# A change to a kernel

A Trainium2 kernel in raw Bass. Each change is traced through the code before it is run; then its result is given, and at the end why.

## The inputs

The reference program's inputs, by name, type and shape:

~~~text
x: float32 [2, 64, 64, 256]
L0_conv_Wq: float32 [256, 256]
L0_conv_Wk: float32 [256, 256]
L0_conv_Wv1: float32 [256, 256]
L0_conv_Wv2: float32 [256, 256]
L0_conv_Wo: float32 [256, 256]
L0_conv_ln_agg_g: float32 [256]
L0_conv_ln_agg_b: float32 [256]
L0_conv_W1: float32 [256, 512]
L0_conv_b1: float32 [512]
L0_conv_W2: float32 [512, 256]
L0_conv_b2: float32 [256]
L0_conv_ln_out_g: float32 [256]
L0_conv_ln_out_b: float32 [256]
L1_conv_mh_in_w: float32 [1160, 256]
L1_conv_mh_conv_w: float32 [640, 1, 4]
L1_conv_mh_conv_b: float32 [640]
L1_conv_mh_dt_bias: float32 [8]
L1_conv_mh_A_log: float32 [8]
L1_conv_mh_D: float32 [8]
L1_conv_mh_norm_w: float32 [512]
L1_conv_mh_out_w: float32 [256, 512]
L1_conv_mv_in_w: float32 [1160, 256]
L1_conv_mv_conv_w: float32 [640, 1, 4]
L1_conv_mv_conv_b: float32 [640]
L1_conv_mv_dt_bias: float32 [8]
L1_conv_mv_A_log: float32 [8]
L1_conv_mv_D: float32 [8]
L1_conv_mv_norm_w: float32 [512]
L1_conv_mv_out_w: float32 [256, 512]
L1_conv_fc_w: float32 [256, 1024]
L1_conv_fc_b: float32 [256]
~~~

## The kernel

This version passes the check below. Parts that the changes do not touch are left out, as marked.

~~~python
from contextlib import ExitStack
import concourse.bass as bass
from concourse import mybir
F32 = mybir.dt.float32
F32R = mybir.dt.float32r
ALU = mybir.AluOpType
ACT = mybir.ActivationFunctionType
AX_X = mybir.AxisListType.X
P = 128
BANK = 512
B, N, E = 2, 64, 256
H = 8
DK = E // H
PAIRS = H // 2
TOK = B * N * N
KT = E // P
F = 2 * E
FT = F // P
STRIPS = 4
STRIP_D = DK // STRIPS
SPLIT = (("hi", "hi"), ("lo", "hi"), ("hi", "lo"))
EPS = 1e-5
SCALE = DK ** -0.5
# ... lines 24 to 32 left out
L = 64
CHUNK = 512
TT = CHUNK // P
SEQS = CHUNK // L
NCHUNK = TOK // CHUNK
A_LOG_MAX = 80.0
def need(eng, sem, value):
    if isinstance(value, int) and value <= 0:
        return
    eng.wait_ge(sem, value)
def need_apart(eng, passed, *waits):
    for sem, value in waits:
        need(eng, sem, value)
    eng.sem_inc(passed, 1)
class Tools:
    def __init__(self, nc, ctx, tag):
        self.nc, self.ctx, self.tag = nc, ctx, tag
    def sb(self, name, shape, dt=F32):
        return self.ctx.enter_context(self.nc.sbuf_tensor(f"{self.tag}_{name}", shape, dt))
    def banks(self, n=8):
        return [self.ctx.enter_context(self.nc.psum_tensor(f"{self.tag}_bank{i}", [P, BANK], F32)) for i in range(n)]
    def sem(self, name):
        return self.nc.alloc_semaphore(name=f"{self.tag}_{name}")
class Chain:
    def __init__(self, eng, sem, base=0):
        self.eng, self.sem, self.base, self.n = eng, sem, base, 0
# ... lines 59 to 63 left out
    def wait(self):
        self.eng.wait_ge(self.sem, self.value())
# ... lines 66 to 73 left out
def block_attention(nc, x, W, qk_dram, v_dram, out_dram):
    NB = 3
    WB = 8
    EB = 4
    DD = 22
# ... lines 79 to 92 stand in the diff
        sb, sem = t_.sb, t_.sem
        bank = t_.banks(NB)
        X_ = [ctx.enter_context(nc.psum_tensor(f"att_x{u}", [P, BANK], F32)) for u in range(2)]
# ... lines 96 to 102 stand in the diff
        with early:
            e_ = Tools(nc, early, "att")
            wqk = e_.sb("wqk", [P, 2, KT, E])
            wqk_ = {n: e_.sb(f"wqk_{n}", [P, 2, KT, E], F32R) for n in ("hi", "lo")}
            qk = [e_.sb(f"qk{u}", [P, 4, CHUNK]) for u in range(2)]
        att = [sb("att0", [P, B * N, N])]
# ... lines 109 to 115 stand in the diff
            xT = {n: [e_.sb(f"xT{u}_{n}", [P, KT, CHUNK], F32R) for u in range(2)] for n in ("hi", "lo")}
        att.append(sb("att1", [P, B * N, N]))
        av = [sb(f"av{u}", [P, 2, DK, N]) for u in range(2)]
        ev = [sb(f"ev{u}", [P, EB, BANK]) for u in range(2)]
# ... lines 120 to 126 stand in the diff
        summed = sem("summed")
        exped, inverted, normed = sem("exped"), sem("inverted"), sem("normed")
        turned, t_copied, t_by_dve = sem("turned"), sem("t_copied"), sem("t_by_dve")
        qk_w_loaded, v_w_loaded, w_split = sem("qk_w_loaded"), sem("v_w_loaded"), sem("w_split")
        x_loaded = [sem(f"x_loaded{u}") for u in range(NX)]
# ... lines 132 to 138 stand in the diff
        o_copied, o_stored = sem("o_copied"), [sem(f"o_stored{u}") for u in range(2)]
        v1_dram = v_dram.rearrange("(b i l) (v r h d) -> v r b h l i d", b=B, i=N, v=2, r=PAIRS, h=2)[0]
        v2_dram = v_dram.rearrange("(b l j) (v r h d) -> v r b h l j d", b=B, l=N, v=2, r=PAIRS, h=2)[1]
# ... lines 142 to 144 left out
        T_ = [[X_[0][:, :], X_[1][:, :]], part[1:3]]
        Q_ = [b[:, :] for b in bank] + part
        x_rows = x.rearrange("(g t p) c -> g p t c", t=TT, p=P)
        qk_out = qk_dram.rearrange("(m p) t -> p m t", p=P)
        v_out = v_dram.rearrange("(g t p) c -> g p t c", t=TT, p=P)
# ... lines 150 to 155 left out
        NC = PAIRS * B
# ... lines 157 to 162 left out
        INVERT_AT = {exp_step[k * JK + JK - 1] + 2: k for k in range(NK)}
# ... lines 164 to 169 stand in the diff
                if u < 2 * XN:
                    need(sp, transposed, 2 * (u - NX) + 2)
                    sp.dma_start(xin[u % NX][:, :, :], x_rows[u % XN]).then_inc(x_loaded[u % NX], 16)
            def load_q(n):
                need(sp, scored, n * NG)
                for b in range(B):
                    sp.dma_start(q[b * 64:(b + 1) * 64, :],
                                 qk_dram[n * 64:(n + 1) * 64, b * N * N:(b + 1) * N * N]).then_inc(q_loaded, 16)
# ... lines 178 to 189 stand in the diff
            def load_v1(c, half):
                for h2 in range(2):
                    sp.dma_start(v1[half][h2 * N:(h2 + 1) * N, :, :],
                                 v1_dram[c // 2, c % 2, h2][:, half * (N // 2):(half + 1) * (N // 2)])\
                        .then_inc(v1_loaded[half], 16)
            def store(c, e):
                pr, b = c // 2, c % 2
                sp.wait_ge(o_copied, c * N + (e + 1) * EB)
                rows = out_dram[pr * 2 * DK:(pr + 1) * 2 * DK, b * N * N + e * EB * N:b * N * N + (e + 1) * EB * N]
# ... lines 199 to 201 left out
            load_x(0)
            for m, name in enumerate(("Wq", "Wk")):
                sp.dma_start(wqk[:, m], W[name].rearrange("(k p) n -> p k n", p=P)).then_inc(qk_w_loaded, 16)
            load_x(1)
            for m, name in enumerate(("Wv1", "Wv2")):
# ... lines 207 to 213 stand in the diff
            load_k(0, 0)
            load_k(0, 1)
# ... lines 216 to 243 stand in the diff
                    sp.wait_ge(v2_in_sb, c + 1)
# ... lines 245 to 253 stand in the diff
                        load_v1(c + 1, 0 if e == 7 else 1)
                    if c % 2 == 0 and n + 1 < PAIRS and e == 9:
                        load_q(n + 1)
                        load_k(n + 1, 0)
                        load_k(n + 1, 1)
            for u in range(2):
                sp.wait_ge(o_stored[u], 16 * STRIP_D * (B * PAIRS * N // EB // 2))
        PIECES = [(lo, min(lo + BANK // N, DD)) for lo in range(0, DD, BANK // N)]
        NP = len(PIECES)
        def product(eng, t, v2, d0, d1):
            a = att[t // STEPS % 2][:, t % STEPS * 2:t % STEPS * 2 + 2, :]
            return eng.tensor_tensor(av[t % 2][:, :, d0:d1, :], a.unsqueeze(2).broadcast_to((P, 2, d1 - d0, N)),
                                     v2.unsqueeze(1).broadcast_to((P, 2, d1 - d0, N)), ALU.mult)
        def wait_for_att(eng, t):
            if t == 0:
                eng.wait_ge(t_by_dve, N // JB // 2)
                eng.wait_ge(v_done, XN * TT)
            if t % STEPS == 0:
# ... lines 272 to 279 stand in the diff
            def norm(n, k):
                pool.wait_ge(inverted, n * NK + k + 1)
                v = raw[:, k * JK:(k + 1) * JK, :, :]
                pool.tensor_tensor(v, v, rinv[:, k * JK:(k + 1) * JK, :].unsqueeze(3).broadcast_to((P, JK, 2, N)),
                                   ALU.mult).then_inc(normed, 1)
            for t in range(XN):
                for e in range(2):
                    pool.wait_ge(qk_by[e], 2 * t + 2)
                pool.dma_start(qk_out[:, :, t * CHUNK:(t + 1) * CHUNK], qk[t % 2][:, :, :]).then_inc(qk_stored[t % 2], 16)
            for v in range(XN):
                if v in SUM_BESIDE:
# ... lines 291 to 297 stand in the diff
                wait_for_att(pool, t)
# ... lines 299 to 301 left out
                product(pool, t, v2sb[c % 2][:, :, :], DD, DK).then_inc(av_by_pool, 1)
                if n < PAIRS and m in NORM_AT:
                    norm(n, NORM_AT[m])
        @block.vector
        def _(dve):
            def least_of(n, k):
                if k == 0:
                    dve.wait_ge(s_copied, (n + 1) * NG)
                dve.tensor_reduce(least[:, k * JK:(k + 1) * JK, :], raw[:, k * JK:(k + 1) * JK, :, :], AX_X, ALU.min)\
                    .then_inc(least_found, 1)
            def invert(n, k):
                js = slice(k * JK, (k + 1) * JK)
                dve.wait_ge(exped, n * NK + k + 1)
                if n == 0 or k >= SUMS_BY_ACT:
                    dve.tensor_reduce(rsum[:, js, :], raw[:, js, :, :], AX_X, ALU.add).then_inc(summed, 1)
                    dve.wait_ge(summed, k + 1 if n == 0 else NK + (n - 1) * (NK - SUMS_BY_ACT) + k - SUMS_BY_ACT + 1)
                dve.reciprocal(rinv[:, js, :], rsum[:, js, :]).then_inc(inverted, 1)
            def copy_att(n, g):
                dve.wait_ge(turned, n * (N // JB) + g + 1)
                dve.tensor_copy(att[n % 2][:, :, g * JB:(g + 1) * JB],
                                X_[g % 2][:, :].rearrange("p (j m) -> p m j", j=JB)).then_inc(t_by_dve, 1)
            def split_w(n):
                src, loaded, parts = ((wqk[:, :, :, :], qk_w_loaded, wqk_),
                                      (wv[:, :, :, :].rearrange("p k v n -> p k (v n)"), v_w_loaded, wv_))[n]
                hi, lo = (parts[h][:] for h in ("hi", "lo"))
                dve.wait_ge(loaded, 32)
                dve.tensor_copy(hi, src).then_inc(w_split, 1)
                dve.wait_ge(w_split, 2 * n + 1)
                dve.tensor_tensor(lo, src, hi, ALU.subtract).then_inc(w_split, 1)
            def xT_lo(u):
                if u < 2 * XN:
                    for k in range(KT):
                        dve.wait_ge(xT_hi_ready, 2 * u + k + 1)
                        dve.tensor_tensor(xT["lo"][u % 2][:, k, :], T_[u // XN][k], xT["hi"][u % 2][:, k, :],
                                          ALU.subtract).then_inc(xT_lo_ready, 1)
            def evict_qk(t, m):
                if m == 1:
                    need(dve, qk_stored[t % 2], t // 2 * 16)
                dve.wait_ge(qk_done, 4 * t + m + 1)
# ... lines 341 to 349 stand in the diff
                evict_qk(t, 1)
# ... lines 351 to 367 left out
            for t in range(PAIRS * STEPS):
# ... lines 369 to 372 left out
                if first or last:
                    for i, (lo, hi) in enumerate(PIECES):
                        if first:
                            dve.wait_ge(v2_in_ps, NP * c + i + 1)
                        ins = product(dve, t, v2d[:, lo:hi], lo, hi)
# ... lines 378 to 382 left out
                if n < PAIRS and m in LEAST_AT:
                    least_of(n, LEAST_AT[m])
                if n < PAIRS and m in INVERT_AT:
                    invert(n, INVERT_AT[m])
        @block.tensor
        def _(pe):
            pe.wait_ge(ident_set, 2)
            qv = q[:, :].rearrange("p (i l) -> p l i", l=N)
            def scores(n, g):
                c = g * LB // KL
# ... lines 393 to 399 stand in the diff
                    pe.wait_ge(t_copied, att_copied(n - 1) + g - 1)
                else:
# ... lines 402 to 410 stand in the diff
                    pe.wait_ge(normed, n * NK + g // 2 + 1)
                if g >= 2:
                    pe.wait_ge(*((t_copied, t_by_dve)[g % 2], g // 2) if n == 0 else (t_copied, att_copied(n - 1) + g - 1))
                for j in range(JB):
                    mm = pe.transpose(X_[g % 2][:, j * P:(j + 1) * P],
                                      raw[:, g * JB + j].rearrange("p h l -> p (h l)"), ident[:, :])
                mm.then_inc(turned, 1)
            def row(c, i):
# ... lines 419 to 421 left out
                need(pe, o_copied, r - NB + 1)
                for s in range(STRIPS):
# ... lines 424 to 427 left out
                    mm = pe.matmul(bank[r % NB][s * M:(s + 1) * M, :], w[i // WB % 2][:, i % WB, s, :],
                                   av[r // 2 % 2][:, i % 2, s * STRIP_D:(s + 1) * STRIP_D, :], start=True, stop=True)
                mm.then_inc(i_done, 1)
            def turn_x(u):
                if u < 2 * XN:
                    pe.wait_ge(x_loaded[u % NX], u // NX * 16 + 16)
# ... lines 434 to 438 left out
                    for k in range(KT):
                        for tile in range(TT):
                            mm = pe.transpose(T_[u // XN][k][:, tile * P:(tile + 1) * P],
                                              xin[u % NX][:, tile, k * P:(k + 1) * P], ident[:, :])
# ... lines 443 to 453 left out
            def project_v(v, tile):
# ... lines 455 to 461 left out
                if r >= 0:
                    pe.wait_ge(v_by[r % 2], r // 2 + 1)
# ... lines 464 to 484 left out
            for t in range(PAIRS * STEPS):
                n, m = t // STEPS + 1, t % STEPS
                if t == 0:
                    for e in range(2):
                        pe.wait_ge(v_by[e], 2 * XN)
                for i in (0, 1):
                    row(t // (N // 2), t % (N // 2) * 2 + i)
                if n < PAIRS:
                    for g in GROUPS[m]:
                        scores(n, g)
                if n < PAIRS and m in TURN_AT:
                    turn(n, TURN_AT[m])
        @block.scalar
        def _(act):
            act.wait_ge(w_zeroed, 2)
            def copy_scores(n, g):
                if g == 0:
                    need(act, turned, n * (N // JB))
                act.wait_ge(scored, n * NG + g + 1)
                act.activation(raw[:, :, :, g * LB:(g + 1) * LB],
                               X_[g % 2][:, :].rearrange("p (l h j) -> p j h l", l=LB, h=2), ACT.Copy, scale=-SCALE)\
                    .then_inc(s_copied, 1)
            def exps(n, j0, j1):
                for j in range(j0, j1):
                    if j % JK == 0:
                        act.wait_ge(least_found, n * NK + j // JK + 1)
                    for h in range(2):
                        a = raw[:, j, h, :]
                        if n == 0 or j >= SUMS_BY_ACT * JK:
                            ins = act.activation(a, a, ACT.Exp, scale=-1.0, bias=least[:, j, h:h + 1])
                        else:
                            ins = act.activation(a, a, ACT.Exp, scale=-1.0, bias=least[:, j, h:h + 1],
                                                 accum_out=rsum[:, j, h:h + 1])
                    if j % JK == JK - 1:
                        ins.then_inc(exped, 1)
# ... lines 520 to 527 stand in the diff
                act.wait_ge(v2_loaded, c * 32 + 32)
                need(act, av_by_pool, (c - 1) * (N // 2))
                act.activation(v2sb[c % 2][:, :, :], v2raw[:, DD:], ACT.Copy).then_inc(v2_in_sb, 1)
            def turn_v2(c, i):
# ... lines 532 to 537 left out
                lo, hi = PIECES[i]
                act.activation(v2d[:, lo:hi], v2raw[:, lo:hi], ACT.Copy).then_inc(v2_in_ps, 1)
            def build(c, k):
                half = k // 4
                if k % 4 == 0:
                    act.wait_ge(v1_loaded[half], c * 32 + 32)
                need(act, i_done, (c * 8 + k - 1) * WB)
                for h2 in range(2):
                    r = slice(h2 * N, (h2 + 1) * N)
                    act.activation(w[k % 2][r, :, :, h2 * 16:h2 * 16 + STRIP_D],
                                   v1[half][r, (k % 4) * WB:(k % 4 + 1) * WB, :]
                                   .rearrange("p i (s d) -> p i s d", s=STRIPS), ACT.Copy).then_inc(w_built, 1)
            def evict(c, i):
# ... lines 551 to 554 left out
                act.activation(ev[e % 2][:, i % EB, :], bank[(c * N + i) % NB][:, :], ACT.Copy).then_inc(o_copied, 1)
# ... lines 556 to 559 left out
            def xT_hi(u):
                if u < 2 * XN:
# ... lines 562 to 565 left out
                    for k in range(KT):
                        act.wait_ge(transposed, 2 * u + k + 1)
                        act.activation(xT["hi"][u % 2][:, k, :], T_[u // XN][k], ACT.Copy).then_inc(xT_hi_ready, 1)
            def evict_qk(t, m):
                if m == 0:
                    need(act, qk_stored[t % 2], t // 2 * 16)
                act.wait_ge(qk_done, 4 * t + m + 1)
# ... lines 573 to 581 stand in the diff
                xT_hi(t + 1)
                evict_qk(t, 2)
# ... lines 584 to 603 left out
            for t in range(PAIRS * STEPS):
# ... lines 605 to 618 left out
                if n < PAIRS and m in TURN_AT:
                    copy_att(n, TURN_AT[m])
                if n < PAIRS:
                    exps(n, *EXPS[m])
class Carried:
    def __init__(self, nc, ctx):
# ... lines 625 to 628 left out
        self.raw = [t_.sb(f"raw{d}", [P, n, NH]) for d in range(2)]
# ... lines 630 to 634 left out
def block_mlp(nc, x, attn_dram, W, x1, mamba, carried):
    with ExitStack() as ctx:
        t_ = Tools(nc, ctx, "mlp")
        sb, sem = t_.sb, t_.sem
        bank = t_.banks()
        WO_, HID_, OUT_ = bank[0:2], bank[2:6], bank[6:8]
# ... lines 641 to 643 left out
        wo, w1, w2 = sb("wo", [P, KT, E]), sb("w1", [P, KT, F]), sb("w2", [P, FT, E])
        b1 = sb("b1", [P, FT])
        row = {n: sb(n, [P, E]) for n in ("g1", "be1", "b2", "g2", "be2")}
        eps = sb("eps", [P, 1])
        att = [sb(f"att{u}", [P, KT, CHUNK]) for u in range(2)]
# ... lines 649 to 655 stand in the diff
        mv = [sb(f"mv{n}", [P, TT, 2]) for n in range(2)]
        std = [sb(f"std{n}", [P, TT]) for n in range(2)]
        rstd = [sb(f"rstd{n}", [P, TT]) for n in range(2)]
        wdt = sb("wdt", [P, KT, 32])
        x1T, raw_rows = sb("x1T", [P, KT, CHUNK]), sb("raw_rows", [P, P])
        win = sb("win", [P, KT, DT0])
        raw, dt, step_, dtb, nega = carried.raw, carried.dt, carried.step, carried.dtb, carried.nega
        ident_set, w_loaded, eps_set = sem("ident_set"), sem("w_loaded"), sem("eps_set")
        wo_loaded, rows_loaded = sem("wo_loaded"), sem("rows_loaded")
        in_loaded = [sem(f"in_loaded{u}") for u in range(2)]
# ... lines 666 to 672 stand in the diff
        o_stored = [sem(f"o_stored{u}") for u in range(2)]
# ... lines 674 to 687 left out
        def _(sp):
            def load(c, u):
                if c >= NCHUNK:
                    return
                need(sp, added, 2 * c - 2)
                sp.dma_start(att[u][:, :, :], attv[:, :, c * CHUNK:(c + 1) * CHUNK]).then_inc(in_loaded[u], 16)
# ... lines 694 to 708 left out
            sp.dma_start(w1[:, :, :], W["W1"].rearrange("(k p) n -> p k n", p=P)).then_inc(w_loaded, 16)
            sp.dma_start(w2[:, :, :], W["W2"].rearrange("(k p) n -> p k n", p=P)).then_inc(w_loaded, 16)
# ... lines 711 to 716 left out
            for c in range(NCHUNK):
# ... lines 718 to 723 left out
            for u in range(2):
                sp.wait_ge(o_stored[u], NCHUNK // 2 * 16)
        @block.gpsimd
        def _(pool):
# ... lines 728 to 733 stand in the diff
                    pool.tensor_copy(carried.win_hi[d][:, k], win[:, k]).then_inc(win_split, 1)
                pool.wait_ge(win_split, 2 * KT * d + KT)
                for k in range(KT):
                    pool.tensor_tensor(carried.win_lo[d][:, k], win[:, k], carried.win_hi[d][:, k], ALU.subtract)\
# ... lines 738 to 740 left out
        def _(pe):
            pe.wait_ge(ident_set, 2)
# ... lines 743 to 749 stand in the diff
                                       wo[:, k, :], start=(k == 0), stop=(k == KT - 1))
                    if t % 2:
                        mm.then_inc(wo_done, 1)
            def turn_h(c, u):
                if c >= NCHUNK:
                    return
                pe.wait_ge(h_ready, c + 1)
                for k in range(KT):
                    for t in range(TT):
                        mm = pe.transpose(WO_[k][:, t * P:(t + 1) * P], h[u][:, t, k * P:(k + 1) * P], ident[:, :])
                    mm.then_inc(h_turned, 1)
            def turn_x1(c):
# ... lines 762 to 764 left out
                pe.wait_ge(hid_ready, FT * min(c + 2, NCHUNK))
                need(pe, rows_copied, c)
                need(pe, raw_copied, 2 * c)
                for k in range(KT):
                    for t in range(TT):
                        mm = pe.transpose(HID_[k][:, t * P:(t + 1) * P], o[c % 2][:, t, k * P:(k + 1) * P], ident[:, :])
                    mm.then_inc(x1_turned, 1)
            def rows_of_dt(c):
# ... lines 773 to 777 left out
                for k in range(KT):
                    for t in range(TT):
                        mm = pe.matmul(HID_[0][t * 32:(t + 1) * 32, 0:P], wdt[:, k, :], x1T[:, k, t * P:(t + 1) * P],
                                       start=(k == 0), stop=(k == KT - 1))
                mm.then_inc(rows_done, 1)
            def turn_rows(c):
                if c < 0:
                    return
# ... lines 786 to 801 stand in the diff
                    if i == 1:
                        turn_rows(c - 2)
                need(pe, w2_added, 2 * c)
                for t in range(TT):
                    for i, k in enumerate(ORDER):
# ... lines 807 to 813 left out
                        turn_h(c + 1, 1 - u)
# ... lines 815 to 820 stand in the diff
                turn_x1(c - 2)
                mlp(c, c % 2)
            for c in (NCHUNK - 2, NCHUNK - 1):
# ... lines 824 to 827 left out
        def _(act):
# ... lines 829 to 832 left out
                act.activation(std[n][:, :], mv[n][:, :, 1], ACT.Sqrt, bias=eps[:, :]).then_inc(rooted[n], 1)
# ... lines 834 to 840 stand in the diff
                need(act, rows_done, c)
                for k in range(KT):
                    act.wait_ge(x1_turned, 2 * c + k + 1)
                    act.activation(x1T[:, k, :], HID_[k][:, :], ACT.Copy).then_inc(x1T_copied, 1)
            def copy_rows(c):
# ... lines 846 to 849 left out
                act.activation(raw_rows[:, :], HID_[0][:, 0:P], ACT.Copy).then_inc(rows_copied, 1)
            def copy_raw(c):
# ... lines 852 to 854 left out
                for d in range(2):
                    act.activation(raw[d][:, c * TT:(c + 1) * TT, :],
                                   HID_[1][:, 0:P].rearrange("p (t h) -> p t h", t=TT)[:, :, d * NH:(d + 1) * NH],
                                   ACT.Copy).then_inc(raw_copied, 1)
            def relu(c, u):
                need(act, w2_done, 2 * c)
                for i, m in enumerate(ORDER):
                    act.wait_ge(hid_done, FT * c + i + 1)
                    act.activation(hid[:, m, :], HID_[m][:, :], ACT.Relu, bias=b1[:, m:m + 1]).then_inc(hid_ready, 1)
                    if i == 0:
                        copy_rows(c - 2)
                    if i == 1:
                        copy_raw(c - 2)
                        if c + 1 < NCHUNK:
# ... lines 869 to 871 left out
            for c in range(NCHUNK):
# ... lines 873 to 881 left out
                if c == 11:
                    act.wait_ge(x_ready, 1)
                    act.activation(step_["e"][:, 0:HN, :], step_["e"][:, 0:HN, :], ACT.Exp, scale=-1.0).then_inc(e_ready, 1)
# ... lines 885 to 897 left out
        def _(dve):
# ... lines 899 to 901 left out
            def layer_norm(n, c, chain, v, out, gain, bias, done):
# ... lines 903 to 912 left out
                for t in range(TT):
                    ins = dve.tensor_scalar(out[:, t, :], v[:, t, :], mv[n][:, t, 0:1], rstd[n][:, t:t + 1],
                                            ALU.subtract, ALU.mult)
# ... lines 916 to 918 left out
            def front(c, u):
                chain = Chain(dve, f_chain, c * LINKS[0])
                dve.wait_ge(in_loaded[u], (c // 2) * 32 + 32)
                need(dve, h_turned, 2 * c - 2)
                for half in range(2):
                    dve.wait_ge(wo_done, 2 * c + half + 1)
                    s = slice(2 * half, 2 * half + 2)
                    dve.tensor_tensor(h[u][:, s, :], WO_[half][:, :].rearrange("p (t e) -> p t e", t=2),
                                      xin[u][:, s, :], ALU.add).then_inc(added, 1)
# ... lines 928 to 933 stand in the diff
                dve.wait_ge(b2_added, c + 1)
                for half in range(2):
                    dve.wait_ge(w2_done, 2 * c + half + 1)
# ... lines 937 to 942 stand in the diff
                layer_norm(1, c, chain, hb[u], o[u], row["g2"], row["be2"], o_ready)
            def softplus(c):
# ... lines 945 to 953 left out
                if c == 10:
                    dve.wait_ge(raw_copied, NCHUNK)
                    dve.tensor_tensor(s["x"], raw[0][:, 0:HN, :], per_head(dtb[0], HN), ALU.add).then_inc(dt_chain, 1)
# ... lines 957 to 959 left out
                if c == 12:
# ... lines 961 to 963 left out
                    dve.scalar_tensor_tensor(out=s["d"], in0=s["u"], scalar=-1.0, in1=s["e"],
                                             op0=ALU.add, op1=ALU.subtract).then_inc(u_ready, 1)
                if c == 14:
# ... lines 967 to 970 left out
                    dve.tensor_tensor(s["lnu"], s["lnu"], s["d"], ALU.subtract).then_inc(dt_chain, 1)
# ... lines 972 to 974 left out
                    dve.wait_ge(dt_chain, 5)
# ... lines 976 to 981 stand in the diff
                back(c, c % 2)
                softplus(c)
def block_mamba(nc, W2, x1, out, prev, carried, dt_dram):
    with ExitStack() as ctx:
        t_ = Tools(nc, ctx, "mb")
        sb, sem = t_.sb, t_.sem
        bank = t_.banks()
        PR_ = bank[0:3]
        G_ = bank[3]
        YA_, YB_ = bank[4:6], bank[6:8]
# ... lines 992 to 995 left out
        ALL = 2 * NCHUNK
# ... lines 997 to 1002 left out
        raw, dtt, step_of_dt, dtb, nega = carried.raw, carried.dt, carried.step, carried.dtb, carried.nega
# ... lines 1004 to 1010 left out
        xT_hi, xT_lo = sb("xT_hi", [P, KT, CHUNK], F32R), sb("xT_lo", [P, KT, CHUNK], F32R)
        cv = sb("cv", [P, GR, CHUNK])
# ... lines 1013 to 1018 left out
        S = sb("S", [P, PAIR, NH * L])
# ... lines 1020 to 1026 left out
        const_set, w_loaded, out_w_loaded = sem("const_set"), sem("w_loaded"), sem("out_w_loaded")
# ... lines 1028 to 1049 left out
        PARTS = [(0, HN, NT, -1), (1, 0, NT, 6)]
# ... lines 1051 to 1069 left out
        def _(sp):
# ... lines 1071 to 1084 left out
            def load_prev(c):
                if NCHUNK <= c < ALL:
                    if c == NCHUNK:
                        for u in range(2):
                            sp.wait_ge(o_stored[u], NCHUNK // 2 * 16)
                    sp.wait_ge(out_read, TT * (c - 1))
                    move("p", c, pv[c % 2], False, pv_loaded[c % 2])
            def load_decay(c):
                if c < ALL:
                    need(sp, scanned, PAIR * c)
                    for q in range(2):
                        src = dt_dram[way(c)].rearrange("(g q n) -> g q n", g=4, q=2)[c % NCHUNK // 4, q]
# ... lines 1097 to 1105 left out
            for d, w in enumerate(W2):
                sp.dma_start(cw[d][:], w["conv_w"]).then_inc(w_loaded, 16)
                sp.dma_start(cb[d][:], w["conv_b"]).then_inc(w_loaded, 16)
            for d, w in enumerate(W2):
                for dst, src in ((out_w[d], w["out_w"].rearrange("(k p) n -> p k n", p=P)),
                                 (fcw[d], w["fc_wT"].rearrange("(k p) n -> p k n", p=P)),
                                 (dskip[d][:, :], w["D"]), (normw[d][:, :], w["norm_w"])):
                    sp.dma_start(dst, src).then_inc(out_w_loaded, 16)
# ... lines 1114 to 1120 left out
            sp.dma_start(dt_dram[2].rearrange("(n p) h -> p n h", p=P), raw[1][:, :, :]).then_inc(raw_stored, 16)
# ... lines 1122 to 1145 left out
        def _(pool):
# ... lines 1147 to 1158 left out
            def inject(c):
                if c in (NCHUNK // 2, NCHUNK):
                    pool.wait_ge(dt_ready, c // (NCHUNK // 2))
# ... lines 1162 to 1178 left out
        def _(pe):
# ... lines 1180 to 1194 left out
            def turn_decay(n, b):
                _, n0, n1, _ = PARTS[n]
# ... lines 1197 to 1323 left out
        def _(act):
            def copy_x1(c):
                need(act, proj_done, NG * c)
                for k in range(KT):
                    act.wait_ge(turned, 2 * c + k + 1)
                    act.activation(xT_hi[:, k, :], PR_[(2, 0)[k]][:, :], ACT.Copy).then_inc(xT_copied, 1)
# ... lines 1330 to 1350 left out
            def copy_xtok(c):
                need(act, y_done, 4 * c)
                for p in range(PAIR):
                    act.wait_ge(xtok_done, PAIR * c + p + 1)
                    act.activation(xtok[:, p, :], PR_[XTOK_BANK[p]][:, :], ACT.Copy).then_inc(xtok_copied, 1)
            def square(c, half):
                act.wait_ge(gated, 2 * c + half + 1)
                s = slice(2 * half, 2 * half + 2)
                act.activation(zs[c % 2][:, s, :], y[:, s, :], ACT.Square).then_inc(squared, 1)
            def copy_sums(c):
                act.wait_ge(ss_done, c + 1)
                need(act, col_done, c)
                act.activation(ssr[:, :], PR_[1][:, :], ACT.Copy).then_inc(ss_copied, 1)
            def exp_negative(n):
                _, n0, n1, _ = PARTS[n]
# ... lines 1366 to 1368 left out
            def log_and_inverse(n):
                _, n0, n1, _ = PARTS[n]
# ... lines 1371 to 1375 left out
            def decay_of(n):
                _, n0, n1, _ = PARTS[n]
                act.wait_ge(prod_ready, n + 1)
                act.activation(step_of_dt["u"][:, n0:n1, :], step_of_dt["u"][:, n0:n1, :], ACT.Exp).then_inc(dA_ready, 1)
            def copy_dAT(n, b):
                _, n0, n1, _ = PARTS[n]
# ... lines 1382 to 1390 left out
            act.wait_ge(w_loaded, 16 * 4)
# ... lines 1392 to 1426 left out
        def _(dve):
# ... lines 1428 to 1439 left out
            def parts_of(n):
                d, n0, n1, _ = PARTS[n]
# ... lines 1442 to 1450 left out
            def one_plus(n):
# ... lines 1452 to 1455 left out
                dve.scalar_tensor_tensor(out=s["d"], in0=s["u"], scalar=-1.0, in1=s["e"],
                                         op0=ALU.add, op1=ALU.subtract).then_inc(u_ready, 1)
# ... lines 1458 to 1479 left out
            def tap(c, j, back):
# ... lines 1481 to 1486 left out
                src = PR_[j % 2][:, :].rearrange("p (s t) -> p s t", s=SEQS)[:, :, 0:L - back]
# ... lines 1488 to 1504 left out
            def add_skip(c, half):
# ... lines 1506 to 1508 left out
                for q in range(2):
                    dve.wait_ge(y_done, 4 * c + 2 * half + q + 1)
# ... lines 1511 to 1519 left out
            def gate(c, half):
                dve.wait_ge(y_read, 4 * c + 2 * half + 2)
                dve.wait_ge(z_silued, CT * c + 2 * half + 2)
# ... lines 1523 to 1527 left out
            def scale_out(c, t):
                if t == 0:
                    if way(c):
                        dve.wait_ge(pv_loaded[c % 2], 64 * ((c - NCHUNK) // 2 + 1))
# ... lines 1532 to 1598 left out
def build(nc, T, out):
    def scratch(name, shape):
        return nc.dram_tensor(name, shape, F32, kind="Internal").ap()
    qk = scratch("qk_t", (2 * E, TOK))
# ... lines 1603 to 1649 left out
~~~

## The check

Each version is built for the chip and then run in the instruction-level simulator with its race detector on. The run must end, and the outputs must be finite and agree with the reference within bounds. A version can fail by a data race, a semaphore race, a deadlock, NaN or inf, wrong values, a read of memory that it has not written, or a refusal by the build. The simulator fills memory that was never written with NaN and refuses most reads of bytes that still belong to an earlier tile.

## Change 1, to the kernel above

~~~diff
--- before.py
+++ after.py
@@ -79,14 +79,14 @@
     M = 32
     LB = 4
     NG = N // LB
-    KL = 8
+    KL = 16
     JB = 4
     JK = 8
     NK = N // JK
     STEPS = N
     XN = TOK // CHUNK
     SUMS_BY_ACT = 5
-    NX = 4
+    NX, NV = 4, 3
     TERMS = [(k, xn, wn) for k in range(KT) for xn, wn in SPLIT]
     with ExitStack() as ctx:
         t_ = Tools(nc, ctx, "att")
@@ -96,7 +96,7 @@
         v2ps = ctx.enter_context(nc.psum_tensor("att_v2ps", [P, 3 * BANK], F32))
         ident = sb("ident", [P, P])
         q = sb("q", [P, N * N])
-        kb = [sb(f"kb{u}", [P, 2, KL, N]) for u in range(2)]
+        kb = [sb(f"kb{u}", [P, KL, N]) for u in range(2)]
         raw = sb("raw", [P, N, 2, N])
         least, rsum, rinv = sb("least", [P, N, 2]), sb("rsum", [P, N, 2]), sb("rinv", [P, N, 2])
         early = ExitStack()
@@ -109,7 +109,7 @@
         early = ExitStack()
         with early:
             e_ = Tools(nc, early, "att")
-            vs = [e_.sb(f"vs{u}", [P, TT, 2 * E]) for u in range(2)]
+            vs = [e_.sb(f"vs{u}", [P, TT, 2 * E]) for u in range(NV)]
             xin = [e_.sb(f"xin{u}", [P, TT, E]) for u in range(NX)]
             wv = e_.sb("wv", [P, KT, 2, E])
             wv_ = {n: e_.sb(f"wv_{n}", [P, KT, 2 * E], F32R) for n in ("hi", "lo")}
@@ -120,7 +120,7 @@
         v1, v2in = [sb(f"v1_{u}", [P, N // 2, DK]) for u in range(2)], sb("v2in", [P, N, DK])
         v2sb = [sb(f"v2sb{u}", [P, DK - DD, N]) for u in range(2)]
         w = [sb(f"w{u}", [P, WB, STRIPS, M]) for u in range(2)]
-        ident_set, kb_zeroed, q_loaded = sem("ident_set"), sem("kb_zeroed"), sem("q_loaded")
+        ident_set, q_loaded = sem("ident_set"), sem("q_loaded")
         k_loaded = [sem(f"k_loaded{u}") for u in range(2)]
         v1_loaded, v2_loaded = [sem(f"v1_loaded{u}") for u in range(2)], sem("v2_loaded")
         scored, s_copied, least_found = sem("scored"), sem("s_copied"), sem("least_found")
@@ -132,7 +132,8 @@
         transposed, xT_hi_ready, xT_lo_ready = sem("transposed"), sem("xT_hi_ready"), sem("xT_lo_ready")
         qk_done, v_done = sem("qk_done"), sem("v_done")
         qk_by, v_by = [[sem(f"{n}_by_{e}") for e in ("act", "dve")] for n in ("qk", "v")]
-        qk_stored, v_stored = [[sem(f"{n}_stored{u}") for u in range(2)] for n in ("qk", "v")]
+        qk_stored = [sem(f"qk_stored{u}") for u in range(2)]
+        v_stored = [sem(f"v_stored{u}") for u in range(NV)]
         v2_in_sb, v2_in_ps, v2_read = sem("v2_in_sb"), sem("v2_in_ps"), sem("v2_read")
         w_zeroed, w_built = sem("w_zeroed"), sem("w_built")
         av_by_dve, av_by_pool, i_done = sem("av_by_dve"), sem("av_by_pool"), sem("i_done")
@@ -164,6 +165,9 @@
         NORM_AT = {m + 1: k for m, k in INVERT_AT.items()}
         TURN_AT = {m + 1 + h: 2 * k + h for m, k in NORM_AT.items() for h in range(2)}
         block = ctx.enter_context(nc.Block())
+        def values_stored(eng, chunks):
+            for u in range(NV):
+                eng.wait_ge(v_stored[u], len(range(u, chunks, NV)) * 16)
         @block.sync
         def _(sp):
             def load_x(u):
@@ -178,12 +182,9 @@
             def load_k(n, c):
                 need(sp, scored, n * NG + (c - 1) * (KL // LB))
                 for b in range(B):
-                    for h2 in range(2):
-                        lo = (2 * b + h2) * DK
-                        src = qk_dram[E + n * 64 + h2 * DK:E + n * 64 + (h2 + 1) * DK,
-                                      b * N * N + c * KL * N:b * N * N + (c + 1) * KL * N]
-                        sp.dma_start(kb[c % 2][lo:lo + DK, h2, :, :], src.rearrange("p (l j) -> p l j", l=KL))\
-                            .then_inc(k_loaded[c % 2], 16)
+                    src = qk_dram[E + n * 64:E + (n + 1) * 64, b * N * N + c * KL * N:b * N * N + (c + 1) * KL * N]
+                    sp.dma_start(kb[c % 2][b * 64:(b + 1) * 64, :, :], src.rearrange("p (l j) -> p l j", l=KL))\
+                        .then_inc(k_loaded[c % 2], 16)
             def load_v2(c):
                 for h2 in range(2):
                     sp.dma_start(v2in[h2 * N:(h2 + 1) * N, :, :], v2_dram[c // 2, c % 2, h2]).then_inc(v2_loaded, 16)
@@ -207,7 +208,6 @@
                 sp.dma_start(wv[:, :, m], W[name].rearrange("(k p) n -> p k n", p=P)).then_inc(v_w_loaded, 16)
             for u in range(2, XN + 4):
                 load_x(u)
-            sp.wait_ge(kb_zeroed, 2)
             for u in range(2):
                 sp.wait_ge(qk_stored[u], XN // 2 * 16)
             load_q(0)
@@ -216,28 +216,22 @@
             for v in (4, 5, 6):
                 load_x(XN + v)
             load_k(0, 2)
-            load_x(XN + 7)
+            for v in (7, 8):
+                load_x(XN + v)
             load_k(0, 3)
-            load_k(0, 4)
-            load_x(XN + 8)
-            load_k(0, 5)
-            load_k(0, 6)
-            load_x(XN + 9)
-            load_k(0, 7)
-            load_x(XN + 10)
+            for v in (9, 10):
+                load_x(XN + v)
             load_q(1)
             load_k(1, 0)
             load_k(1, 1)
             for v in range(11, 15):
                 load_x(XN + v)
-            for u in range(2):
-                sp.wait_ge(v_stored[u], XN // 4 * 16)
+            values_stored(sp, XN // 2)
             load_v2(0)
             for half in range(2):
                 load_v1(0, half)
             load_x(XN + 15)
-            for u in range(2):
-                sp.wait_ge(v_stored[u], XN // 2 * 16)
+            values_stored(sp, XN)
             for c in range(NC):
                 n = c // 2 + 1
                 if c + 1 < NC:
@@ -245,9 +239,8 @@
                     sp.wait_ge(v2_in_ps, 3 * c + 3)
                     load_v2(c + 1)
                 for e in range(N // EB):
-                    if c % 2 == 0 and n < PAIRS:
-                        for k in {0: (2, 3), 1: (4, 5), 2: (6,), 3: (7,)}.get(e, ()):
-                            load_k(n, k)
+                    if c % 2 == 0 and n < PAIRS and e in (1, 2):
+                        load_k(n, e + 1)
                     store(c, e)
                     if c + 1 < NC and e in (7, 14):
                         sp.wait_ge(w_built, (c * 8 + (4 if e == 7 else 8)) * 2)
@@ -272,8 +265,6 @@
                 eng.wait_ge(t_copied, att_copied(t // STEPS))
         @block.gpsimd
         def _(pool):
-            for u in range(2):
-                pool.memset(kb[u][:, :, :, :], 0.0).then_inc(kb_zeroed, 1)
             make_identity(pool, ident, ident_set)
             for u in range(2):
                 pool.memset(w[u][:, :, :, :], 0.0).then_inc(w_zeroed, 1)
@@ -291,7 +282,7 @@
                     norm(0, SUM_BESIDE[v])
                 for e in range(2):
                     pool.wait_ge(v_by[e], 2 * v + 2)
-                pool.dma_start(v_out[v], vs[v % 2][:, :, :]).then_inc(v_stored[v % 2], 16)
+                pool.dma_start(v_out[v], vs[v % NV][:, :, :]).then_inc(v_stored[v % NV], 16)
             for t in range(PAIRS * STEPS):
                 n, m = t // STEPS + 1, t % STEPS
                 c = t // (N // 2)
@@ -341,9 +332,9 @@
                 dve.tensor_copy(qk[t % 2][:, m, :], Q_[(4 * t + m) % 6]).then_inc(qk_by[1], 1)
             def evict_v(v, tile):
                 if tile == 1:
-                    need(dve, v_stored[v % 2], v // 2 * 16)
+                    need(dve, v_stored[v % NV], v // NV * 16)
                 dve.wait_ge(v_done, TT * v + tile + 1)
-                dve.tensor_copy(vs[v % 2][:, tile, :], bank[(TT * v + tile) % NB][:, :]).then_inc(v_by[1], 1)
+                dve.tensor_copy(vs[v % NV][:, tile, :], bank[(TT * v + tile) % NB][:, :]).then_inc(v_by[1], 1)
             split_w(0)
             xT_lo(0)
             for t in range(XN):
@@ -393,7 +384,7 @@
                 if g == 0:
                     pe.wait_ge(q_loaded, n * 32 + 32)
                 if g * LB % KL == 0:
-                    pe.wait_ge(k_loaded[c % 2], (n * (N // KL // 2) + c // 2) * 64 + 64)
+                    pe.wait_ge(k_loaded[c % 2], (n * (N // KL // 2) + c // 2) * 32 + 32)
                 if g < 2 and n == 0:
                     pe.wait_ge(xT_lo_ready, 2 * XN)
                 elif g < 2:
@@ -402,9 +393,11 @@
                     pe.wait_ge(s_copied, n * NG + g - 1)
                 for l4 in range(LB):
                     for b in range(B):
-                        r = slice(b * 64, (b + 1) * 64)
-                        mm = pe.matmul(X_[g % 2][r, l4 * P:(l4 + 1) * P], qv[r, g * LB + l4, :],
-                                       kb[c % 2][r, :, (g * LB + l4) % KL, :], start=True, stop=True)
+                        for h2 in range(2):
+                            r = slice((2 * b + h2) * DK, (2 * b + h2 + 1) * DK)
+                            mm = pe.matmul(X_[g % 2][b * 64:(b + 1) * 64, l4 * P + h2 * N:l4 * P + (h2 + 1) * N],
+                                           qv[r, g * LB + l4, :], kb[c % 2][r, (g * LB + l4) % KL, :],
+                                           start=True, stop=True)
                 mm.then_inc(scored, 1)
             def turn(n, g):
                 if g % 2 == 0:
@@ -520,8 +513,7 @@
             def copy_att(n, g):
                 act.wait_ge(turned, n * (N // JB) + g + 1)
                 if n == 1 and g == 0:
-                    for u in range(2):
-                        act.wait_ge(v_stored[u], XN // 2 * 16)
+                    values_stored(act, XN)
                 act.activation(att[n % 2][:, :, g * JB:(g + 1) * JB],
                                X_[g % 2][:, :].rearrange("p (j m) -> p m j", j=JB), ACT.Copy).then_inc(t_copied, 1)
             def turn_v2_of_pool(c):
@@ -573,9 +565,9 @@
                 act.activation(qk[t % 2][:, m, :], Q_[(4 * t + m) % 6], ACT.Copy).then_inc(qk_by[0], 1)
             def evict_v(v, tile):
                 if tile == 0:
-                    need(act, v_stored[v % 2], v // 2 * 16)
+                    need(act, v_stored[v % NV], v // NV * 16)
                 act.wait_ge(v_done, TT * v + tile + 1)
-                act.activation(vs[v % 2][:, tile, :], bank[(TT * v + tile) % NB][:, :], ACT.Copy).then_inc(v_by[0], 1)
+                act.activation(vs[v % NV][:, tile, :], bank[(TT * v + tile) % NB][:, :], ACT.Copy).then_inc(v_by[0], 1)
             xT_hi(0)
             for t in range(XN):
                 evict_qk(t, 0)
@@ -649,7 +641,8 @@
         xin = [sb(f"xin{u}", [P, TT, E]) for u in range(2)]
         h = [sb(f"h{u}", [P, TT, E]) for u in range(2)]
         hb = [sb(f"hb{u}", [P, TT, E]) for u in range(2)]
-        hT = [sb(f"hT{u}", [P, KT, CHUNK]) for u in range(2)]
+        hT = {n: [sb(f"hT{u}_{n}", [P, KT, CHUNK], F32R) for u in range(2)] for n in ("hi", "lo")}
+        w1_ = {n: sb(f"w1_{n}", [P, KT, F], F32R) for n in ("hi", "lo")}
         hid = sb("hid", [P, FT, CHUNK])
         o = [sb(f"o{u}", [P, TT, E]) for u in range(2)]
         stats = [sb(f"stats{n}", [P, TT, 6]) for n in range(2)]
@@ -666,7 +659,8 @@
         wo_done, added = sem("wo_done"), sem("added")
         moments, rooted = [sem(f"moments{n}") for n in range(2)], [sem(f"rooted{n}") for n in range(2)]
         f_chain, b_chain = sem("f_chain"), sem("b_chain")
-        h_ready, h_turned, hT_ready = sem("h_ready"), sem("h_turned"), sem("hT_ready")
+        h_ready, h_turned, hT_hi_ready, hT_lo_ready = sem("h_ready"), sem("h_turned"), sem("hT_hi_ready"), sem("hT_lo_ready")
+        w1_split = sem("w1_split")
         hid_done, hid_ready, w2_done, w2_added = sem("hid_done"), sem("hid_ready"), sem("w2_done"), sem("w2_added")
         o_ready, b2_added = sem("o_ready"), sem("b2_added")
         passed = sem("passed")
@@ -728,6 +722,12 @@
             pool.memset(eps[:, :], EPS).then_inc(eps_set, 1)
             make_identity(pool, ident, ident_set)
             pool.memset(wdt[:, :, :], 0.0).then_inc(wdt_zeroed, 1)
+            pool.wait_ge(w_loaded, 32)
+            for k in range(KT):
+                pool.tensor_copy(w1_["hi"][:, k], w1[:, k]).then_inc(w1_split, 1)
+            pool.wait_ge(w1_split, KT)
+            for k in range(KT):
+                pool.tensor_tensor(w1_["lo"][:, k], w1[:, k], w1_["hi"][:, k], ALU.subtract).then_inc(w1_split, 1)
             for d in range(2):
                 pool.wait_ge(win_loaded, 16 * d + 16)
                 for k in range(KT):
@@ -743,7 +743,7 @@
             pe.wait_ge(wo_loaded, 16)
             def times_wo(c, u):
                 pe.wait_ge(in_loaded[u], (c // 2) * 32 + 32)
-                need(pe, hT_ready, 2 * c)
+                need(pe, hT_lo_ready, 2 * c)
                 for t in range(TT):
                     for k in range(KT):
                         mm = pe.matmul(WO_[t // 2][:, (t % 2) * E:(t % 2 + 1) * E], att[u][:, k, t * P:(t + 1) * P],
@@ -786,16 +786,16 @@
                 pe.wait_ge(rows_copied, c + 1)
                 pe.transpose(HID_[1][:, 0:P], raw_rows[:, :], ident[:, :]).then_inc(raw_done, 1)
             def mlp(c, u):
-                pe.wait_ge(hT_ready, 2 * c + 2)
+                pe.wait_ge(hT_lo_ready, 2 * c + 2)
                 for i, m in enumerate(ORDER):
                     need(pe, hid_ready, FT * (c - 1) + i + 1)
                     if c >= 2 and m == 0:
                         pe.wait_ge(rows_copied, c - 1)
                     if c >= 2 and m == 1:
                         pe.wait_ge(raw_copied, 2 * (c - 1))
-                    for k in range(KT):
-                        mm = pe.matmul(HID_[m][:, :], w1[:, k, m * P:(m + 1) * P], hT[u][:, k, :],
-                                       start=(k == 0), stop=(k == KT - 1))
+                    for n, (k, xn, wn) in enumerate([(k, xn, wn) for k in range(KT) for xn, wn in SPLIT]):
+                        mm = pe.matmul(HID_[m][:, :], w1_[wn][:, k, m * P:(m + 1) * P], hT[xn][u][:, k, :],
+                                       start=(n == 0), stop=(n == 3 * KT - 1))
                     mm.then_inc(hid_done, 1)
                     if i == 0:
                         rows_of_dt(c - 2)
@@ -815,6 +815,7 @@
             times_wo(0, 0)
             turn_h(0, 0)
             pe.wait_ge(w_loaded, 32)
+            pe.wait_ge(w1_split, 2 * KT)
             for c in range(NCHUNK):
                 if c + 1 < NCHUNK:
                     times_wo(c + 1, 1 - c % 2)
@@ -834,7 +835,7 @@
             def copy_hT(c, u):
                 for k in range(KT):
                     act.wait_ge(h_turned, 2 * c + k + 1)
-                    act.activation(hT[u][:, k, :], WO_[k][:, :], ACT.Copy).then_inc(hT_ready, 1)
+                    act.activation(hT["hi"][u][:, k, :], WO_[k][:, :], ACT.Copy).then_inc(hT_hi_ready, 1)
             def copy_x1T(c):
                 if c < 0:
                     return
@@ -928,6 +929,12 @@
                 dve.wait_ge(added, 2 * c + 2)
                 layer_norm(0, c, chain, h[u], h[u], row["g1"], row["be1"], h_ready)
                 dve.wait_ge(h_ready, c + 1)
+            def low_of_hT(c, u):
+                if c < NCHUNK:
+                    for k in range(KT):
+                        dve.wait_ge(hT_hi_ready, 2 * c + k + 1)
+                        dve.tensor_tensor(hT["lo"][u][:, k, :], WO_[k][:, :], hT["hi"][u][:, k, :], ALU.subtract)\
+                            .then_inc(hT_lo_ready, 1)
             def back(c, u):
                 chain = Chain(dve, b_chain, c * LINKS[1])
                 dve.tensor_tensor(hb[u][:, :, :], h[u][:, :, :], wide(row["b2"]), ALU.add).then_inc(b2_added, 1)
@@ -937,6 +944,8 @@
                     s = slice(2 * half, 2 * half + 2)
                     dve.tensor_tensor(hb[u][:, s, :], OUT_[half][:, :].rearrange("p (t e) -> p t e", t=2),
                                       hb[u][:, s, :], ALU.add).then_inc(w2_added, 1)
+                    if half == 0:
+                        low_of_hT(c + 1, 1 - u)
                 dve.wait_ge(w2_added, 2 * c + 2)
                 need(dve, o_stored[u], (c // 2) * 16)
                 need(dve, x1_turned, 2 * (c - 1))
@@ -976,6 +985,7 @@
                     dve.wait_ge(nega_chain, 6)
                     dve.tensor_tensor(s["u"], dt[0][:, 0:HN, :], per_head(nega[0], HN), ALU.mult).then_inc(prod_ready, 1)
             front(0, 0)
+            low_of_hT(0, 0)
             for c in range(NCHUNK):
                 if c + 1 < NCHUNK:
                     front(c + 1, 1 - c % 2)
~~~

### Trace

1. The diff, in order.
   - KL goes from 8 to 16 and NV=3 is new. kb becomes [P,16,64] with no zero half, so kb_zeroed, its memsets and its SP wait go.
   - vs has 3 buffers and v_stored 3 semaphores; values_stored is new. load_k makes 2 DMAs per chunk. The SP prologue and the per-e key loads are reordered.
   - k_loaded counts in 32s. scores runs four K=32 matmuls per l4 into X_.
   - In the MLP, hT and w1 become hi/lo F32R pairs. hT_hi_ready, hT_lo_ready and w1_split are new, Pool splits w1, PE runs six terms per HID bank, and DVE gets low_of_hT.

2. Key counts. There are N//KL = 4 chunks per n and g*LB//KL = g//4. Chunk 0 gives k_loaded[0] = 32, chunk 2 gives 64, and chunk 0 of n=1 gives 96. PE waits for (n*2 + c//2)*32 + 32, which is 32, 64 and 96. load_k(0,2) needs scored ≥ 4, the end of chunk 0's groups 0 to 3. load_k(1,0) needs 12, the end of chunk 2. Each reload follows the last read of its buffer, and the next increments follow the satisfied wait.

3. Does removing the zeroing leave unwritten kb bytes? Each load writes partitions b*64 to b*64+63, all 16 l and all 64 j. The two DMAs cover 128 partitions. The matmul reads kb[c % 2][r, (g*LB+l4) % KL, :], inside them. Partition order is (h2, d), the same as in q. No byte is unwritten.

4. SP order. Group 8 formerly needed chunk 4, loaded in the prologue before x8 and in the loop at e=1. Now it needs chunk 2, before x7 and at e=1. Group 12 needed chunk 6 before x9 and at e=2, and now needs chunk 3 at the same places. In the loop the new waits (scored 4 at e=1, 8 at e=2) are no later than the old ones (8 and 10). In the prologue x7 now follows scored ≥ 4, formerly ≥ 2. PE's order there is in left-out lines 464 to 484, so that one point stays undecided.

5. NV=3. Chunk v=3 reuses vs[0] and both evictors wait v_stored[0] ≥ 16; v=15 waits 80, the five earlier stores 0,3,6,9,12. values_stored(8) asks 48, 48, 32, which is exactly chunks 0 to 7. values_stored(16) asks 96, 80, 80. Two stores cannot overlap on one semaphore, since eviction v+3 waits for store v. The counts agree.

6. Space and aliasing in attention. Early now holds vs 24576, xin 16384, wv 4096, wv_ 8192 and xT 16384, 69632 bytes in all. The late buffers (att1 32768, av 32768, ev 16384 and more) exceed that and do not grow, so no new peak arises.
   If addresses are stacked, ev now starts at 65536 and overlaps the last xT buffer, which it did not before. An eviction needs a PE row product (its wait is in left-out lines 551 to 554), and those follow all projections on PE; the Trainium skill's tensor page has matmuls complete in program order. av over xin and xT waits `v_done, XN * TT`; att1 over vs and part of xin waits `values_stored(act, XN)`.

7. The score matmuls. For l4=0, b=0 the trips are:
   - h2=0: r = 0:32, output X_[g % 2][0:64, 0:64];
   - h2=1: r = 32:64, output X_[g % 2][0:64, 64:128].

   For b=1 they are rows 64:96 and 96:128, output partitions 64:128, same columns. For l4=3 the columns are 384:448 and 448:512. All stay in one 2 KiB bank. The sums themselves are right: each has K=32 and start=True, columns are disjoint, and nothing accumulates.

8. Can the h2=0 and h2=1 matmuls run at once? Their operands start at partitions 0 and 32, so they lie in different row groups. The Trainium skill's TensorE page says that such tiles run concurrently, with starts about 4 ns apart. Its PSUM page says that different row tiles cannot access one bank at the same time, and that two TensorE writes from different row tiles of one tiling mode into one bank and quadrant raise PSUM_COLLISION or give silently wrong sums. Here both write quadrants 0 and 1 of the same X_ bank.
   Before the change each b was one K=64 matmul: row tile 0:64 wrote quadrants 0 and 1, row tile 64:128 wrote quadrants 2 and 3. No two shared a quadrant; the zero half of kb made that possible.

9. Is there an order between them? The inner body has no wait and no increment; `mm.then_inc(scored, 1)` stands after all 16 matmuls. Queue order is the only relation, and completion order does not separate two overlapping write streams. The conflict occurs in scores(0,0), and again in every group. It does not close.

10. MLP weights. Pool waits w_loaded 32, copies two hi parts (w1_split 2), waits 2, then writes two lo parts (4). PE waits 2*KT = 4 before the first mlp. Both operands of each term are F32R, and each output is 512 fp32, one bank. SBUF grows by 16 KiB in a block whose printed buffers total roughly 90 KiB; carried sizes are not printed.

11. hT. ACT writes hi, DVE waits hT_hi_ready 2c+k+1 and reads WO_[k]; PE's times_wo(c+2) waits hT_lo_ready 2c+4 before overwriting WO_. low_of_hT(c+1) writes the buffer that mlp(c-1) read, after w2_done 2c+1, a later PE instruction. low_of_hT(0,0) follows front(0,0) and precedes times_wo(1)'s need of 2. ACT reading WO_[1] while DVE reads WO_[0] uses separate banks. Whether ACT issues copy_hT(c+1) before the root of layer norm 1 for c is in left-out lines 873 to 881; the printed lines show no cycle.

12. Forecast. Buffers, counters and the new low parts close where they are printed. The standing fault is step 8: consecutive matmuls from different row tiles write one bank and quadrant with nothing between them, from the first score group on. That is a PSUM bank conflict. The residual doubt is whether the race detector holds two matmuls of one queue against each other; if it does not, the values come out right and the version would pass.

Verdict before the run: it fails with a data race (chance of passing: 42 in 100).

### Result

The version failed with a data race.

~~~text
PsumBankConflict: PSUM bank conflict (core 0): PE WRITE(att_x0) and the earlier PE WRITE(att_x0) both use PSUM bank 3, partitions 0-31, and nothing orders them: the earlier instruction is PE instruction #591 and engine PE is only synchronized with PE instructions through #572. PSUM collision: two Tensor Engine matmuls from different row tiles (stationary operands at SBUF partitions 0 and 32, tiling mode 32x64) write the same PSUM bank quadrant (partitions 0-63 and 0-63) without ordering. The PE array runs different row tiles of one tiling mode concurrently; on trn2 this is NRT error 1004 (PSUM_COLLISION) at 4 or more fp32 columns per matmul and silently wrong sums at 1-2 columns.
Prior Instruction I-3849 :  PE Matmult wait:S[att_xT_lo_ready]>=32 out=[dt.float32@att_x0_set:[[512, 64], [1, 64]]] in=[dt.float32@att_kb0_set:[[1024, 32], [1, 64]], dt.float32@att_q_set:[[4096, 32], [64, 64]]] start_tensor_calc=True stop_tensor_calc=True tile_size=(32, 64) tile_position=(0, 0) 
Current Instruction I-3850 :  PE Matmult out=[dt.float32@att_x0_set+64:[[512, 64], [1, 64]]] in=[dt.float32@att_kb0_set+32768:[[1024, 32], [1, 64]], dt.float32@att_q_set+131072:[[4096, 32], [64, 64]]] start_tensor_calc=True stop_tensor_calc=True tile_size=(32, 64) tile_position=(32, 0) 
~~~

## Trying a fix

Step 8: I-3849 and I-3850 are `scores(0, 0)`, l4=0, b=0, h2=0 and 1, row tiles 0 and 32, both into `att_x0` partitions 0-63. The repair tried here orders the halves; one completion wait per group suffices, because the two row tiles within a half write separate quadrants.

~~~diff
--- before.py
+++ after.py
@@ -125,4 +125,5 @@
         v1_loaded, v2_loaded = [sem(f"v1_loaded{u}") for u in range(2)], sem("v2_loaded")
         scored, s_copied, least_found = sem("scored"), sem("s_copied"), sem("least_found")
+        half_scored = sem("half_scored")
         summed = sem("summed")
         exped, inverted, normed = sem("exped"), sem("inverted"), sem("normed")
@@ -392,12 +393,14 @@
                 else:
                     pe.wait_ge(s_copied, n * NG + g - 1)
-                for l4 in range(LB):
-                    for b in range(B):
-                        for h2 in range(2):
+                for h2 in range(2):
+                    if h2 == 1:
+                        pe.wait_ge(half_scored, n * NG + g + 1)
+                    for l4 in range(LB):
+                        for b in range(B):
                             r = slice((2 * b + h2) * DK, (2 * b + h2 + 1) * DK)
                             mm = pe.matmul(X_[g % 2][b * 64:(b + 1) * 64, l4 * P + h2 * N:l4 * P + (h2 + 1) * N],
                                            qv[r, g * LB + l4, :], kb[c % 2][r, (g * LB + l4) % KL, :],
                                            start=True, stop=True)
-                mm.then_inc(scored, 1)
+                    mm.then_inc((half_scored, scored)[h2], 1)
             def turn(n, g):
                 if g % 2 == 0:
~~~

Each group's eight h2=0 matmuls end with an increment that PE awaits before h2=1; the count is n*NG+g+1, and the next increment follows that wait. Within a half, row tiles 0 and 64, or 32 and 96, keep to separate quadrants. `scored` still rises once per group. One more semaphore is spent. The first fault may hide others: x7 behind scored ≥ 4 and the MLP order on ACT. These look likely to hold. Chance of passing: 80 in 100.

The patched version passed the check.

The pass confirms that the `half_scored` wait orders the two halves of each group and that nothing hidden behind the first fault fails the check; the patched version was not run on a chip. The patch cures the fault, with somewhat more order than needed: `b=0, h2=0` and `b=1, h2=1` write separate quadrants, yet the wait orders them too. The order of x7 and of ACT was a guess at left-out lines; no hunk was tested alone.

## Why change 1 failed

The deciding rule stands in the Trainium skill's PSUM page: different row tiles of one tiling mode may not write one bank and quadrant at the same time. The array runs such tiles concurrently, so queue order is not enough. Disjoint columns do not help.

In the passing kernel one K=64 matmul per `b` contracted both heads against a half-zeroed `kb`; its two row tiles wrote different quadrants.

A chip would be harmed too: at 64 columns per matmul, the skill page and the message give error 1004.

The trace in hindsight. The forecast was right. Step 8 decided it, and step 9 found no order between the two writes; both hold.

The result settles step 12's doubt: the detector does hold two matmuls of one queue against each other. The patched version keeps the key, store and MLP hunks and ran to its end, so in the simulator the order left undecided in step 4 and the possible cycle in step 11 do not deadlock. Steps 4, 6 and 11 rested partly on left-out lines, and said so. No second fault showed.

To carry over. When matmuls use different row tiles, as after a split along K, list the row tile and the PSUM bank and quadrants of each: disjoint columns and queue order do not separate writes from different row tiles of one tiling mode into one bank quadrant.
